# A change to a kernel

A Trainium2 kernel in raw Bass. Each change is traced through the code before it is run; then its result is given, and at the end why.

## The inputs

The reference program's inputs, by name, type and shape:

~~~text
x: float32 [6250, 256]
src: int32 [100000]
dst: int32 [100000]
edge_type_16: int32 [100000]
L0_gnn_relvectors: float32 [16, 256]
L0_gnn_w_ih: float32 [768, 256]
L0_gnn_w_hh: float32 [768, 256]
L0_gnn_b_ih: float32 [768]
L0_gnn_b_hh: float32 [768]
L0_ffn_sW1: float32 [256, 256]
L0_ffn_sb1: float32 [256]
L0_ffn_sW2: float32 [256, 128]
L0_ffn_sb2: float32 [128]
L0_ffn_sW3: float32 [128, 256]
L0_ffn_sb3: float32 [256]
L0_ffn_eW1: float32 [4, 256, 128]
L0_ffn_eb1: float32 [4, 128]
L0_ffn_eW2: float32 [4, 128, 64]
L0_ffn_eb2: float32 [4, 64]
L0_ffn_eW3: float32 [4, 64, 256]
L0_ffn_eb3: float32 [4, 256]
L0_ffn_gW: float32 [256, 4]
L0_ffn_gb: float32 [4]
L1_gnn_W: float32 [256, 256]
L1_gnn_b: float32 [256]
L1_ffn_Wr: float32 [256, 8]
L1_ffn_br: float32 [8]
L1_ffn_ln_g: float32 [8, 256]
L1_ffn_ln_b: float32 [8, 256]
L1_ffn_W1: float32 [8, 256, 1024]
L1_ffn_b1: float32 [8, 1024]
L1_ffn_W2: float32 [8, 1024, 256]
L1_ffn_b2: float32 [8, 256]
~~~

## The kernel

This version passes the check below. Parts that the changes do not touch are left out, as marked.

~~~python
from contextlib import ExitStack
import concourse.bass as bass
from concourse import mybir
F32 = mybir.dt.float32
BF16 = mybir.dt.bfloat16
I32 = mybir.dt.int32
ALU = mybir.AluOpType
ACT = mybir.ActivationFunctionType
AX = mybir.AxisListType.X
ds = bass.ds
P = 128
N = 6250
D = 256
C = D // P
NE = 100000
RELS = 16
NT = (N + P - 1) // P
NPAD = NT * P
GW = 4
GROUPS = NT // GW
W = GW * P
EP, EJ = 112, 7
# ... lines 23 to 27 left out
PARTS = 3
# ... lines 29 to 32 left out
E0 = 4
E1 = 8
TT = 256
SUB = TT // P
CAP = NPAD + TT
RW = D + 1
CREDIT = 1
LOOP = "the loop's bounds and the edge windows keep it inside"
def program(nc, a, out):
    assert NT == GROUPS * GW + 1 and EP * EJ * P >= NE
    def narrow(value, low, high):
        return nc.s_assert_within(value, low, high, skip_runtime_bounds_check_because=LOOP)
    with ExitStack() as ctx:
        def sem(name):
            return ctx.enter_context(nc.semaphore(name))
        def sb(name, shape, dt, where=None):
            return (where or ctx).enter_context(nc.sbuf_tensor(name, shape, dt))
        bank = [ctx.enter_context(nc.psum_tensor(f"bank{i}", [P, 512], F32)) for i in range(8)]
        table1 = nc.dram_tensor("table1", (NPAD, PARTS * D), BF16).ap()
        table2 = nc.dram_tensor("table2", (NPAD, PARTS * D), BF16).ap()
# ... lines 53 to 55 left out
        ident = sb("ident", [P, P], F32)
        ustrict = sb("ustrict", [P, P], F32)
        ones = sb("ones", [P, P], F32)
        eps = sb("eps", [P, 1], F32)
        zeros = sb("zeros", [P, W], F32)
        inv_deg = sb("inv_deg", [P, NT], F32)
        row_wt = sb("row_wt", [P, NT * 2], F32)
        place = sb("place", [P, NT * 2], I32)
# ... lines 64 to 66 left out
        def x_cols(first, count):
            return x_res[:, ds(first * D, count * D)]
        graph = ctx.enter_context(ExitStack())
# ... lines 70 to 72 left out
        windows = sb("windows", [1, 3 * NT], I32, graph)
        rounds = sb("rounds", [1, NT + 1], I32, graph)
        early = sb("early", [1, NT], I32, graph)
# ... lines 76 to 82 stand in the diff
        idx = sb("idx", [P, M * U], I32, graph)
        spare = sb("spare", [P, 4], F32, graph)
        h4 = sb("h4", [P, GW, D], F32, graph)
        stats = sb("stats", [P, GW, 6], F32, graph)
        mean_var = sb("mean_var", [P, GW, 2], F32, graph)
        stdev = sb("stdev", [P, GW], F32, graph)
        rstd = sb("rstd", [P, GW], F32, graph)
        part = sb("part", [P, GW, PARTS * D], BF16, graph)
        rest = sb("rest", [P, 2, 2, D], F32, graph)
        ln_mean = sb("ln_mean", [P, NT], F32, graph)
        ln_rstd = sb("ln_rstd", [P, NT], F32, graph)
        t0 = sb("t0", [P, C, W], F32, graph)
        consts_ready = sem("consts_ready")
# ... lines 96 to 100 left out
        def settled(eng):
            eng.sem_inc(waits_passed, 1)
        class Chain:
            def __init__(self, eng, name, per):
                self.eng, self.sem, self.per = eng, sem(name), per
            def begin(self, round_):
                base = round_ * self.per
                self.base, self.n = base if isinstance(base, int) else self.eng.snap(base), 0
            def link(self, instruction):
                self.n += 1
                instruction.then_inc(self.sem, 1)
                self.eng.wait_ge(self.sem, self.base + self.n)
            def end(self):
# ... lines 114 to 123 stand in the diff
                last = nc.vector.bn_aggr(mean_var[:, i, :], stats[:, i, :])
# ... lines 125 to 133 stand in the diff
            act.wait_ge(var_ready, g + 1)
            nc.scalar.activation(stdev[:, 0:w], mean_var[:, 0:w, 1], ACT.Sqrt,
                                 bias=eps[:, 0:1]).then_inc(std_ready, 1)
# ... lines 137 to 139 left out
        def wt(name, shape):
            weights[name] = sb(name, shape, F32, layer0)
            return weights[name]
# ... lines 143 to 146 left out
        sW1 = wt("sW1", [P, C, D])
        sW2 = wt("sW2", [P, C, P])
        sW3 = wt("sW3", [P, D])
# ... lines 150 to 155 stand in the diff
        bhh = wt("bhh", [P, 6])
        brz = wt("brz", [P, 4])
        b_l1 = wt("b_l1", [P, 6])
        b_l2 = wt("b_l2", [P, 3])
        b_l3 = wt("b_l3", [E0 + 1, D])
# ... lines 161 to 188 left out
        s_var = sem("s_var")
        s_std = sem("s_std")
        s_h = sem("s_h")
# ... lines 192 to 199 left out
        with nc.Block() as block:
# ... lines 201 to 278 left out
                def group(g, w):
                    ln_sqrt(act, s_var, s_std, g, w)
                    for half in range((w + 1) // 2):
                        k = min(2, w - 2 * half)
                        lo = 2 * half
                        act.wait_ge(s_h, g + 1)
                        act.wait_ge(s_left, g + CREDIT)
                        nc.scalar.activation(part[:, lo:lo + k, 0:D], h4[:, lo:lo + k, :],
                                             ACT.Copy).then_inc(s_hi, 1)
                    for half in range((w + 1) // 2):
                        k = min(2, w - 2 * half)
                        lo = 2 * half
                        act.wait_ge(s_r1, 2 * g + half + 1)
                        nc.scalar.activation(part[:, lo:lo + k, D:2 * D], rest[:, half, 0:k, :],
                                             ACT.Copy).then_inc(s_mid, 1)
                    for half in range((w + 1) // 2):
                        k = min(2, w - 2 * half)
                        lo = 2 * half
                        act.wait_ge(s_r2, 2 * g + half + 1)
                        nc.scalar.activation(part[:, lo:lo + k, 2 * D:3 * D], rest[:, half, 0:k, :],
                                             ACT.Copy).then_inc(s_lo, 1)
# ... lines 300 to 307 left out
            def _(dve):
# ... lines 309 to 335 left out
                low = bmm[0:EP, 1, :].unsqueeze(1).to_broadcast([EP, NT, EJ])
# ... lines 337 to 369 left out
                chain.link(nc.vector.tensor_scalar(rounds[:, 0:NT], windows[:, 2 * NT:3 * NT], float(M - 1), None,
                                                   ALU.add))
                chain.link(nc.vector.tensor_tensor(rounds[:, NT:NT + 1], rounds[:, NT - 1:NT],
# ... lines 373 to 378 stand in the diff
                        for j0 in range(0, blocks, 4):
                            k = min(4, blocks - j0)
                            turned += 1
# ... lines 382 to 386 left out
                chain.end()
                chain = Chain(dve, "table1_chain", 4)
                dve.wait_ge(x_loaded, 16)
# ... lines 390 to 400 stand in the diff
                        dve.wait_ge(s_hi, 2 * g + half + 1)
                        dve.wait_ge(s_lo, CREDIT + 2 * g)
                        nc.vector.tensor_tensor(rest[:, half, 0:k, :], h4[:, lo:lo + k, :],
                                                part[:, lo:lo + k, 0:D], ALU.subtract).then_inc(s_r1, 1)
                    for half in range((w + 1) // 2):
                        k, lo = min(2, w - 2 * half), 2 * half
                        dve.wait_ge(s_mid, CREDIT + 2 * g + half + 1)
                        nc.vector.tensor_tensor(rest[:, half, 0:k, :], rest[:, half, 0:k, :],
                                                part[:, lo:lo + k, D:2 * D], ALU.subtract).then_inc(s_r2, 1)
                    chain.end()
# ... lines 411 to 414 left out
            def _(pe):
                pe.wait_ge(consts_ready, 6)
# ... lines 417 to 486 left out
        def pool_rounds(pool, q, r0, r1):
            with pool.Fori(r0, r1) as r:
                for m in range(M):
                    n = pool.snap(r * M + m)
                    pool.wait_ge(q.idx_landed, n * 16 + 16)
                    pool.wait_ge(q.used, n + 1 + MH - M)
                    settled(pool)
                    for s in range(m * U, (m + 1) * U):
                        nc.gpsimd.indirect_dma_start(
                            out=rows[:, s, :], out_offset=None, in_=q.table,
                            in_offset=bass.IndirectOffsetOnAxis(idx[:, s:s + 1], axis=0)).then_inc(q.landed[m], 16)
                    if m == 0:
                        pool.wait_ge(q.landed[M - 1], r * (16 * U) + 16)
                    else:
                        pool.wait_ge(q.landed[m - 1], r * (16 * U) + 16 * U)
                    pool.sem_inc(q.rows_ready, 1)
        def pool_end(pool, q, r):
            pool.wait_ge(q.landed[M - 1], r * (16 * U) + 16)
            pool.sem_inc(q.rows_ready, 1)
        def rounds_value(eng, t, low):
            return eng.value_load(rounds[0:1, ds(t, 1)], min_val=low, max_val=NT * CHUNKS // (U * M) + 1)
        def dve_onehots(dve, q, t, late):
# ... lines 509 to 511 left out
            def block_onehots(j):
# ... lines 513 to 523 left out
                last.then_inc(q.hot, 1)
# ... lines 525 to 527 left out
                        block_onehots(j)
            else:
                with dve.Fori(0, first_blocks) as j:
# ... lines 531 to 538 stand in the diff
                pe.wait_ge(q.hot, n + 1)
                pe.wait_ge(q.rows_ready, n + M + 1)
# ... lines 541 to 560 stand in the diff
            return f
        def router_logits(f, chain, logits, w, experts):
            lg = f["lg"][:, 0:w, 0:experts]
# ... lines 564 to 567 left out
        def router_choice(f, chain, w, experts):
            def wide(v):
# ... lines 570 to 584 left out
        red4 = sb("red4", [P, GW, D + RELS], F32, layer0)
# ... lines 586 to 592 left out
        a2T = sb("a2T", [P, 3, W], F32, layer0)
        gate5 = sb("gate5", [P, GW, E1], F32, layer0)
        gT = sb("gT", [E0 + 1, W], F32, layer0)
        deg = sb("deg", [P, GW], F32, layer0)
        f0 = router_buffers("f0", layer0)
# ... lines 598 to 611 stand in the diff
            for c in range(C):
# ... lines 613 to 619 stand in the diff
            pe.wait_ge(S["hi_done"], CREDIT + 2 * g)
            pe.wait_ge(S["r1_done"], CREDIT + 2 * g)
            for c in range(C):
# ... lines 623 to 653 left out
        def pe_d2(pe, g, w):
# ... lines 655 to 667 left out
        def pe_d3(pe, g, w):
# ... lines 669 to 671 left out
            for i in range(w):
# ... lines 673 to 676 left out
                last = nc.tensor.matmul(bank[2][:, o], ones[0:1, :], gb[:, :], start=False, stop=True,
                                        skip_group_check=True)
# ... lines 679 to 690 left out
            for pair in range(2):
                pe.wait_ge(S["l1_act"], 6 * g + 4 + 2 * pair)
                for r in range(2):
                    e = 2 * pair + r
                    last = nc.tensor.matmul(bank[L2_BANKS[1 + pair]][r * 64:(r + 1) * 64, 0:n], eW2[:, e, :],
# ... lines 696 to 719 stand in the diff
            for half, lo, k in halves(w):
                for i in range(lo, lo + k):
                    o = slice((i - lo) * D, (i - lo + 1) * D)
                    for c in range(C):
# ... lines 724 to 730 stand in the diff
            for c in range(C):
                last = nc.scalar.activation(hT[:, c, 0:n], bank[c][:, 0:n], ACT.Copy)
            last.then_inc(S["hT_sb"], 1)
            act.wait_ge(S["ct_ps"], g + 1)
            nc.scalar.activation(ctT[:, 0:n], bank[2][0:RELS, 0:n], ACT.Copy).then_inc(S["ct_sb"], 1)
# ... lines 736 to 747 left out
        def act_d2(act, g, w):
# ... lines 749 to 754 left out
        def act_d3(act, g, w):
# ... lines 756 to 761 left out
            for j, b in enumerate(L2_BANKS):
                act.wait_ge(S["l2_ps"], 3 * g + j + 1)
                nc.scalar.activation(a2T[:, j, 0:n], bank[b][:, 0:n], ACT.Relu,
                                     bias=b_l2[:, j:j + 1]).then_inc(S["l2_act"], 1)
            act.wait_ge(S["lg_ready"], g + 1)
            nc.scalar.activation(f0["ex"][:, 0:w, 0:E0], f0["lg"][:, 0:w, 0:E0], ACT.Exp).then_inc(S["ex_ready"], 1)
            act.wait_ge(S["mm_ready"], g + 1)
            nc.scalar.activation(f0["e"][:, 0:w], f0["m"][:, 0:w], ACT.Exp).then_inc(S["em_ready"], 1)
        def act_d4(act, g, w):
            n = w * P
            act.wait_ge(S["gT_ps"], g + 1)
            nc.scalar.activation(gT[:, 0:n], bank[2][0:E0 + 1, 0:n], ACT.Copy).then_inc(S["gT_sb"], 1)
            ln_sqrt(act, S["x2_var"], S["x2_std"], g, w)
        def act_d5(act, g, w):
            act_turned(act, g, w, 1, 5, "h2T_ps", "h2T_sb", CREDIT)
            act.wait_ge(S["table2_out"], 16 * g + 16)
            for half, lo, k in halves(w):
# ... lines 779 to 809 stand in the diff
            last.then_inc(S["redT_sb"], 1)
            for c in range(C):
                b_in, b_hn = ((3, 4), (2, 5))[c]
                dve.wait_ge(S["hn_ps"], 2 * g + c + 1)
                dve.wait_ge(S["r_act"], 2 * g + c + 1)
                nc.vector.scalar_tensor_tensor(tT[:, c, 0:n], bank[b_hn][:, 0:n], bhh[:, 4 + c:5 + c], rT[:, c, 0:n],
                                               ALU.add, ALU.mult).then_inc(S["t1_done"], 1)
                dve.wait_ge(S["t1_done"], 2 * g + c + 1)
                dve.wait_ge(S["in_ps"], 2 * g + c + 1)
                nc.vector.tensor_tensor(tT[:, c, 0:n], tT[:, c, 0:n], bank[b_in][:, 0:n],
                                        ALU.add).then_inc(S["t2_done"], 1)
            for c in range(C):
                dve.wait_ge(S["n_act"], 2 * g + c + 1)
                chain.link(nc.vector.tensor_tensor(tT[:, c, 0:n], hT[:, c, 0:n], nT[:, c, 0:n], ALU.subtract))
                chain.link(nc.vector.tensor_tensor(tT[:, c, 0:n], tT[:, c, 0:n], zT[:, c, 0:n], ALU.mult))
                nc.vector.tensor_tensor(nT[:, c, 0:n], nT[:, c, 0:n], tT[:, c, 0:n], ALU.add).then_inc(S["hnew"], 1)
# ... lines 826 to 836 stand in the diff
            dve.wait_ge(S["ex_ready"], g + 1)
            router_choice(f0, chain, w, E0)
            m1, m2, w1, w2, e = (f0[k][:, 0:w] for k in ("m1", "m2", "w1", "w2", "e"))
            nc.vector.tensor_tensor(f0["m"][:, 0:w], m2, m1, ALU.subtract).then_inc(S["mm_ready"], 1)
            dve.wait_ge(S["em_ready"], g + 1)
# ... lines 842 to 845 left out
            wide = [v.unsqueeze(2).to_broadcast([P, w, E0]) for v in (w1, w2)]
            chain.link(nc.vector.tensor_tensor(eq1, eq1, wide[0], ALU.mult))
            chain.link(nc.vector.tensor_tensor(eq2, eq2, wide[1], ALU.mult))
            nc.vector.memset(gate5[:, 0:w, E0:E0 + 1], 1.0)
# ... lines 850 to 910 stand in the diff
            @block.gpsimd
            def _(pool):
                pool_begin(pool, q1, 0)
                total_rounds = rounds_value(pool, NT, 1)
                pool_rounds(pool, q1, 0, total_rounds)
                pool_end(pool, q1, total_rounds)
            @block.tensor
# ... lines 918 to 939 stand in the diff
        f1 = router_buffers("f1", graph)
        chosen = sb("chosen", [P, GW, E1], F32, graph)
        rank = sb("rank", [P, GW, E1], F32, graph)
        total = sb("total", [P, GW, E1], F32, graph)
# ... lines 944 to 948 left out
        q2 = Gather("g2", table2, False)
        names = ("var std xn_ready xnT_ps xnT_sb logit_ps lg_ready ex_ready chosen_ready rank_ps pos_ready "
                 "scattered").split()
        R = {n: sem("r_" + n) for n in names}
        def pe_e1(pe, g, w):
            n = w * P
            pe.wait_ge(R["xn_ready"], g + 1)
# ... lines 956 to 959 left out
            last.then_inc(R["xnT_ps"], 1)
            pe.wait_ge(R["xnT_sb"], g + 1)
            for i in range(w):
# ... lines 963 to 966 left out
                last = nc.tensor.matmul(bank[2][:, o], ones[0:1, :], br[:, :], start=False, stop=True,
                                        skip_group_check=True)
            last.then_inc(R["logit_ps"], 1)
        def pe_e2(pe, g, w):
# ... lines 971 to 977 stand in the diff
            act.wait_ge(R["xnT_ps"], g + 1)
            for c in range(C):
                last = nc.scalar.activation(t0[:, c, 0:n], bank[c][:, 0:n], ACT.Copy)
            last.then_inc(R["xnT_sb"], 1)
            act.wait_ge(R["lg_ready"], g + 1)
# ... lines 983 to 998 stand in the diff
        def dve_e2(dve, chain, g, w):
            dve.wait_ge(R["ex_ready"], g + 1)
            router_choice(f1, chain, w, E1)
# ... lines 1002 to 1015 stand in the diff
            for s_ in range(2):
                chain.link(nc.vector.tensor_tensor(eq[s_], eq[s_], rank[:, 0:w, :], ALU.mult))
                chain.link(nc.vector.tensor_reduce(pos_f[:, 0:w, s_], eq[s_], AX, ALU.add))
# ... lines 1019 to 1029 stand in the diff
            settled(pool)
            for i in range(w):
                for s_ in range(2):
# ... lines 1033 to 1039 stand in the diff
            @block.gpsimd
# ... lines 1041 to 1058 stand in the diff
            @block.tensor
# ... lines 1060 to 1069 stand in the diff
                start.begin(0)
# ... lines 1071 to 1079 stand in the diff
                start.link(nc.vector.tensor_single_scalar(tiles_i, tiles_i, TT.bit_length() - 1, ALU.arith_shift_right))
                start.link(nc.vector.memset(lists[0:1, 2 * E1:2 * E1 + 1], 0))
                for e in range(E1):
# ... lines 1083 to 1092 left out
        xs = sb("xs", [P, SUB, RW], F32, ffn)
        to = sb("to", [P, SUB], I32, ffn)
# ... lines 1095 to 1101 left out
        def expert_tiles(eng, body, before_expert=None):
# ... lines 1103 to 1111 left out
        with nc.Block() as block:
            @block.sync
            def _(sp):
                with sp.Fori(0, E1) as e:
                    rows_ = sp.value_load(lists[0:1, ds(e, 1)], min_val=0, max_val=NPAD)
                    at = narrow(rows_ + e * CAP, 0, E1 * CAP - TT)
# ... lines 1118 to 1258 left out
                def group(g, b, pair, w):
                    dve.wait_ge(y_landed[b], pair * 16 + 16)
                    for s in range(2):
                        for i in range(w):
                            t = g * GW + i
                            if s == 1 and i == 0:
                                dve.wait_ge(c_half, g + 1)
                            last = nc.vector.scalar_tensor_tensor(
                                x_cols(t, 1), y[b][:, i, s * D:(s + 1) * D], row_wt[:, ds(t * 2 + s, 1)], x_cols(t, 1),
                                ALU.mult, ALU.add)
                            if s == 1:
                                last.then_inc(c_used, 1)
                        if s == 0:
                            last.then_inc(c_half, 1)
# ... lines 1273 to 1302 left out
~~~

## The check

Each version is built for the chip and then run in the instruction-level simulator with its race detector on. The run must end, and the outputs must be finite and agree with the reference within bounds. A version can fail by a data race, a semaphore race, a deadlock, NaN or inf, wrong values, a read of memory that it has not written, or a refusal by the build. The simulator fills memory that was never written with NaN and refuses most reads of bytes that still belong to an earlier tile.

## Change 1, to the kernel above

~~~diff
--- before.py
+++ after.py
@@ -76,7 +76,7 @@
         tbase = sb("tbase", [P, NT], F32, graph)
         iota_row = sb("iota_row", [P, P], BF16, graph)
         zlhs = zeros[:, 0:P // 2].bitcast(BF16)
-        zrhs = zeros[:, 0:136].bitcast(BF16)
+        zrhs = zeros[:, 0:2 * D // 2].bitcast(BF16)
         rows = sb("rows", [P, M * U, PARTS * D], BF16, graph)
         onehot = sb("onehot", [P, MH * U, P], BF16, graph)
         typehot = sb("typehot", [P, MH * U, RELS], BF16, graph)
@@ -114,10 +114,12 @@
                 assert self.n <= self.per, self.n
                 if self.n < self.per:
                     self.eng.sem_inc(self.sem, self.per - self.n)
-        def ln_stats(dve, chain, var_ready, std_ready, g, w):
+        def first_window(g):
+            return 0 if isinstance(g, int) and g == 0 else g * GW - (GW - 1)
+        def ln_stats(dve, chain, var_ready, std_ready, g, w, w0):
             settled(dve)
             for i in range(w):
-                last = nc.vector.bn_stats(stats[:, i, :], x_cols(g * GW + i, 1))
+                last = nc.vector.bn_stats(stats[:, i, :], x_cols(w0 + i, 1))
             chain.link(last)
             settled(dve)
             for i in range(w):
@@ -125,9 +127,9 @@
             last.then_inc(var_ready, 1)
             dve.wait_ge(std_ready, g + 1)
             chain.link(nc.vector.reciprocal(rstd[:, 0:w], stdev[:, 0:w]))
-        def ln_apply(g, w):
+        def ln_apply(w0, w):
             for i in range(w):
-                last = nc.vector.tensor_scalar(h4[:, i, :], x_cols(g * GW + i, 1), mean_var[:, i, 0:1],
+                last = nc.vector.tensor_scalar(h4[:, i, :], x_cols(w0 + i, 1), mean_var[:, i, 0:1],
                                                rstd[:, i:i + 1], ALU.subtract, ALU.mult)
             return last
         def ln_sqrt(act, var_ready, std_ready, g, w):
@@ -150,6 +152,7 @@
         eW1 = wt("eW1", [P, E0, C, P])
         eW2 = wt("eW2", [P, E0, 64])
         eW3 = wt("eW3", [P, 2, D])
+        sel = wt("sel", [E0, E0 * 64])
         gW = wt("gW", [P, C, E0])
         Wr = wt("Wr", [P, C, E1])
         bih = wt("bih", [P, 6])
@@ -373,6 +376,9 @@
                                                    windows[:, 2 * NT - 1:2 * NT], ALU.add))
                 chain.link(nc.vector.tensor_single_scalar(rounds[:, :], rounds[:, :], M.bit_length() - 1,
                                                           ALU.arith_shift_right))
+                dve.wait_ge(consts_ready, 6)
+                nc.vector.tensor_copy(sel[:, :].rearrange("p (e k) -> p e k", k=64),
+                                      ident[0:E0, 0:E0].unsqueeze(2).to_broadcast([E0, E0, 64]))
                 turned = 0
                 for n, (dst, blocks) in enumerate(((wihT, 6), (whhT, 6), (gcnT, 2))):
                     for c in range(C):
@@ -390,11 +396,11 @@
                 dve.wait_ge(x_tail_loaded, 16)
                 def group(g, w):
                     chain.begin(g)
-                    ln_stats(dve, chain, s_var, s_std, g, w)
+                    ln_stats(dve, chain, s_var, s_std, g, w, g * GW)
                     nc.vector.tensor_copy(ln_mean[:, ds(g * GW, w)], mean_var[:, 0:w, 0])
                     nc.vector.tensor_copy(ln_rstd[:, ds(g * GW, w)], rstd[:, 0:w])
                     dve.wait_ge(s_mid, CREDIT + 2 * g)
-                    ln_apply(g, w).then_inc(s_h, 1)
+                    ln_apply(g * GW, w).then_inc(s_h, 1)
                     dve.wait_ge(s_h, g + 1)
                     for half in range((w + 1) // 2):
                         k, lo = min(2, w - 2 * half), 2 * half
@@ -531,8 +537,10 @@
                     block_onehots(j)
         def pe_window(pe, q, t, acc):
             first, blocks, before = window_values(pe, t)
+            wide, low = acc
             width = D + RELS if q.with_types else D
-            nc.tensor.matmul(acc[:, 0:width], zlhs, zrhs[:, 0:width], start=True, stop=False, skip_group_check=True)
+            nc.tensor.matmul(wide[:, 0:2 * D], zlhs, zrhs[:, 0:2 * D], start=True, stop=False, skip_group_check=True)
+            nc.tensor.matmul(low[:, 0:width], zlhs, zrhs[:, 0:width], start=True, stop=False, skip_group_check=True)
             with pe.Fori(0, blocks) as j:
                 n = pe.snap(before + j)
                 slot, hot_slot = ring(pe, n, M), ring(pe, n, MH)
@@ -541,20 +549,23 @@
                 for s in range(U):
                     at, hot_at = ds(narrow(slot + s, 0, M * U - 1), 1), ds(narrow(hot_slot + s, 0, MH * U - 1), 1)
                     hot = onehot[:, hot_at, :].rearrange("p a e -> p (a e)")
-                    for part_ in range(PARTS):
-                        last = nc.tensor.matmul(acc[:, 0:D], hot,
-                                                rows[:, at, part_ * D:(part_ + 1) * D].rearrange("p a d -> p (a d)"),
-                                                start=False, stop=False, skip_group_check=True)
+                    nc.tensor.matmul(wide[:, 0:2 * D], hot, rows[:, at, 0:2 * D].rearrange("p a d -> p (a d)"),
+                                     start=False, stop=False, skip_group_check=True)
+                    last = nc.tensor.matmul(low[:, 0:D], hot, rows[:, at, 2 * D:3 * D].rearrange("p a d -> p (a d)"),
+                                            start=False, stop=False, skip_group_check=True)
                     if q.with_types:
-                        last = nc.tensor.matmul(acc[:, D:width], hot, typehot[:, hot_at, :].rearrange("p a d -> p (a d)"),
+                        last = nc.tensor.matmul(low[:, D:width], hot, typehot[:, hot_at, :].rearrange("p a d -> p (a d)"),
                                                 start=False, stop=False, skip_group_check=True)
                 last.then_inc(q.used, 1)
-            nc.tensor.matmul(acc[:, 0:width], zlhs, zrhs[:, 0:width], start=False, stop=True,
+            nc.tensor.matmul(wide[:, 0:2 * D], zlhs, zrhs[:, 0:2 * D], start=False, stop=True, skip_group_check=True)
+            nc.tensor.matmul(low[:, 0:width], zlhs, zrhs[:, 0:width], start=False, stop=True,
                              skip_group_check=True).then_inc(q.done, 1)
-        def pe_windows(pe, q, g, i):
-            if not (isinstance(g, int) and g == 0 and i < 2):
-                pe.wait_ge(q.evacuated, g * GW + i - 1)
-            pe_window(pe, q, g * GW + i, bank[6 + i % 2])
+        def pe_windows(pe, q, g, i, accs):
+            t = first_window(g) + i
+            pair = len(accs) - 1 if isinstance(t, int) and t == 0 else i % len(accs)
+            if not (isinstance(t, int) and t < len(accs)):
+                pe.wait_ge(q.evacuated, t - len(accs) + 1)
+            pe_window(pe, q, t, accs[pair])
         def router_buffers(name, where):
             f = {k: sb(f"{name}_{k}", [P, GW, E1], F32, where) for k in ("lg", "ex", "p", "c", "eq1", "eq2", "p2")}
             f.update({k: sb(f"{name}_{k}", [P, GW], F32, where) for k in ("m", "m1", "m2", "i", "s", "w1", "w2", "e")})
@@ -598,14 +609,15 @@
         q1 = Gather("g1", table1, True)
         names = ("h4_ready hT_ps ct_ps ct_sb redT_ps hT_sb redT_sb r_ps z_ps in_ps hn_ps r_act z_act t1_done t2_done "
                  "n_act hnew back_ps x1_var x1_std h1_ready h1T_ps h1T_sb gate_ps l1_ps l1_act l2_ps l2_act "
-                 "lg_ready ex_ready mm_ready em_ready gates_ready gT_ps gT_sb l3_ps comb_done x2_var x2_std "
+                 "lg_ready ex_ready mm_ready em_ready gates_ready gT_ps gT_sb spread_ps gated l3_ps x2_var x2_std "
                  "h2_ready h2T_ps h2T_sb xt_ps hi_done r1_done mid_done r2_done lo_done table2_out").split()
         S = {n: sem("d_" + n) for n in names}
-        L3_BANKS = ((1, 5, 2), (3, 4, 0))
         L1_BANKS = (5, 3, 4, 0, 1, 5)
         L2_BANKS = (3, 4, 0)
         def halves(w):
             return [(half, 2 * half, min(2, w - 2 * half)) for half in range((w + 1) // 2)]
+        def per_half(w):
+            return 1 if w > 2 else 2
         def pe_d1(pe, g, w):
             n = w * P
             pe.wait_ge(S["h4_ready"], g + 1)
@@ -613,7 +625,7 @@
                 for i in range(w):
                     last = nc.tensor.transpose(bank[c][:, i * P:(i + 1) * P], h4[:, i, c * P:(c + 1) * P], ident[:, :])
             last.then_inc(S["hT_ps"], 1)
-            pe.wait_ge(q1.evacuated, g * GW + w)
+            pe.wait_ge(q1.evacuated, first_window(g) + w)
             for i in range(w):
                 last = nc.tensor.transpose(bank[2][0:RELS, i * P:(i + 1) * P], red4[:, i, D:D + RELS], ident[:, :])
             last.then_inc(S["ct_ps"], 1)
@@ -696,24 +708,31 @@
                                             a1T[:, 2 + e, 0:n], start=True, stop=True)
                 last.then_inc(S["l2_ps"], 1)
         def pe_d4(pe, g, w):
+            n = w * P
             pe.wait_ge(S["gates_ready"], g + 1)
             for i in range(w):
                 last = nc.tensor.transpose(bank[2][0:E0 + 1, i * P:(i + 1) * P], gate5[:, i, 0:E0 + 1], ident[:, :])
             last.then_inc(S["gT_ps"], 1)
             pe.wait_ge(S["gT_sb"], g + 1)
             pe.wait_ge(S["l2_act"], 3 * g + 3)
-            for i in range(w):
-                if i >= 2:
-                    pe.wait_ge(S["comb_done"], GW * g + i - 1)
-                b_s, b_02, b_13 = (bank[b] for b in L3_BANKS[i % 2])
-                o = slice(i * P, (i + 1) * P)
-                nc.tensor.matmul(b_s[:, 0:D], a2T[:, 0, o], sW3[:, :], start=True, stop=False)
-                nc.tensor.matmul(b_s[:, 0:D], gT[:, o], b_l3[:, :], start=False, stop=True)
-                for r, b in enumerate((b_02, b_13)):
+            for pair, b in enumerate((1, 5)):
+                nc.tensor.matmul(bank[b][:, 0:n], sel[:, pair * P:(pair + 1) * P], gT[0:E0, 0:n],
+                                 start=True, stop=True).then_inc(S["spread_ps"], 1)
+            for half, lo, k in halves(w):
+                for i in range(lo, lo + k):
+                    acc = bank[3 + half][:, (i - lo) * D:(i - lo + 1) * D]
+                    nc.tensor.matmul(acc, a2T[:, 0, i * P:(i + 1) * P], sW3[:, :], start=i == lo, stop=False,
+                                     skip_group_check=True)
+                    nc.tensor.matmul(acc, gT[:, i * P:(i + 1) * P], b_l3[:, :], start=False, stop=False,
+                                     skip_group_check=True)
+            pe.wait_ge(S["gated"], 2 * g + 2)
+            for half, lo, k in halves(w):
+                for i in range(lo, lo + k):
+                    acc = bank[3 + half][:, (i - lo) * D:(i - lo + 1) * D]
                     for pair in range(2):
-                        last = nc.tensor.matmul(b[:, pair * D:(pair + 1) * D], a2T[r * 64:(r + 1) * 64, 1 + pair, o],
-                                                eW3[r * 64:(r + 1) * 64, pair, :], start=True, stop=True)
-                last.then_inc(S["l3_ps"], 1)
+                        last = nc.tensor.matmul(acc, a2T[:, 1 + pair, i * P:(i + 1) * P], eW3[:, pair, :],
+                                                start=False, stop=pair == 1, skip_group_check=True)
+                last.then_inc(S["l3_ps"], per_half(w))
         def pe_d5(pe, g, w):
             turn(g, w, 1, 5, "h2_ready", "h2T_ps", pe)
             pe.wait_ge(S["h2T_sb"], g + 1)
@@ -724,7 +743,7 @@
                         nc.tensor.matmul(bank[3 + half][:, o], t0[:, c, i * P:(i + 1) * P], gcnT[:, c, :],
                                          start=c == 0, stop=False)
                     last = nc.tensor.matmul(bank[3 + half][:, o], ones[0:1, :], gcn_b[:, :], start=False, stop=True)
-                last.then_inc(S["xt_ps"], 1)
+                last.then_inc(S["xt_ps"], per_half(w))
         def act_d1(act, g, w):
             n = w * P
             act.wait_ge(S["hT_ps"], g + 1)
@@ -779,31 +798,32 @@
                 act.wait_ge(S["xt_ps"], 2 * g + half + 1)
                 nc.scalar.activation(part[:, lo:lo + k, 0:D],
                                      bank[3 + half][:, 0:k * D].rearrange("p (t d) -> p t d", d=D),
-                                     ACT.Copy).then_inc(S["hi_done"], 1)
+                                     ACT.Copy).then_inc(S["hi_done"], per_half(w))
             for half, lo, k in halves(w):
                 act.wait_ge(S["r1_done"], CREDIT + 2 * g + half + 1)
                 nc.scalar.activation(part[:, lo:lo + k, D:2 * D], rest[:, half, 0:k, :],
-                                     ACT.Copy).then_inc(S["mid_done"], 1)
+                                     ACT.Copy).then_inc(S["mid_done"], per_half(w))
             for half, lo, k in halves(w):
                 act.wait_ge(S["r2_done"], 2 * g + half + 1)
                 nc.scalar.activation(part[:, lo:lo + k, 2 * D:3 * D], rest[:, half, 0:k, :],
-                                     ACT.Copy).then_inc(S["lo_done"], 1)
-            act.wait_ge(S["lo_done"], CREDIT + 2 * g + len(halves(w)))
-            act.dma_start(table2[ds(g * W, w * P), :].rearrange("(t p) d -> p t d", p=P),
+                                     ACT.Copy).then_inc(S["lo_done"], per_half(w))
+            act.wait_ge(S["lo_done"], CREDIT + 2 * g + 2)
+            act.dma_start(table2[ds(first_window(g) * P, w * P), :].rearrange("(t p) d -> p t d", p=P),
                           part[:, 0:w, :]).then_inc(S["table2_out"], 16)
+        def normalised(dve, g, w):
+            dve.wait_ge(S["h2T_ps"], CREDIT + g)
+            for i in range(w):
+                t = first_window(g) + i
+                last = nc.vector.tensor_scalar(h4[:, i, :], x_cols(t, 1), ln_mean[:, ds(t, 1)], ln_rstd[:, ds(t, 1)],
+                                               ALU.subtract, ALU.mult)
+            last.then_inc(S["h4_ready"], 1)
         def dve_d1(dve, chain, g, w):
             n = w * P
             chain.begin(g)
-            dve.wait_ge(S["h2T_ps"], CREDIT + g)
-            for i in range(w):
-                t = g * GW + i
-                last = nc.vector.tensor_scalar(h4[:, i, :], x_cols(t, 1), ln_mean[:, ds(t, 1)], ln_rstd[:, ds(t, 1)],
-                                               ALU.subtract, ALU.mult)
-            last.then_inc(S["h4_ready"], 1)
-            dve.wait_ge(q1.evacuated, g * GW + w)
+            dve.wait_ge(q1.evacuated, first_window(g) + w)
             chain.link(nc.vector.tensor_reduce(deg[:, 0:w], red4[:, 0:w, D:D + RELS], AX, ALU.add))
             chain.link(nc.vector.tensor_scalar(deg[:, 0:w], deg[:, 0:w], 1.0, None, ALU.add))
-            nc.vector.reciprocal(inv_deg[:, ds(g * GW, w)], deg[:, 0:w])
+            nc.vector.reciprocal(inv_deg[:, ds(first_window(g), w)], deg[:, 0:w])
             dve.wait_ge(S["redT_ps"], g + 1)
             for c in range(C):
                 last = nc.vector.tensor_copy(redT[:, c, 0:n], bank[3 + c][:, 0:n])
@@ -826,11 +846,11 @@
         def dve_d2(dve, chain, g, w):
             dve.wait_ge(S["back_ps"], g + 1)
             for half, lo, k in halves(w):
-                xs = x_cols(g * GW + lo, k)
+                xs = x_cols(first_window(g) + lo, k)
                 last = nc.vector.tensor_tensor(xs, xs, bank[3 + half][:, 0:k * D], ALU.add)
             chain.link(last)
-            ln_stats(dve, chain, S["x1_var"], S["x1_std"], g, w)
-            ln_apply(g, w).then_inc(S["h1_ready"], 1)
+            ln_stats(dve, chain, S["x1_var"], S["x1_std"], g, w, first_window(g))
+            ln_apply(first_window(g), w).then_inc(S["h1_ready"], 1)
         def dve_d3(dve, chain, g, w):
             dve.wait_ge(S["gate_ps"], g + 1)
             router_logits(f0, chain, bank[2][:, 0:w * E0], w, E0).then_inc(S["lg_ready"], 1)
@@ -850,61 +870,70 @@
             chain.link(nc.vector.tensor_tensor(gate5[:, 0:w, 0:E0], eq1, eq2, ALU.add))
             dve.sem_inc(S["gates_ready"], 1)
         def dve_d4(dve, chain, g, w):
-            for i in range(w):
-                dve.wait_ge(S["l3_ps"], GW * g + i + 1)
-                b_s, b_02, b_13 = (bank[b] for b in L3_BANKS[i % 2])
-                xs = x_cols(g * GW + i, 1)
-                chain.link(nc.vector.tensor_tensor(xs, xs, b_s[:, 0:D], ALU.add))
-                for e in range(E0):
-                    b = (b_02, b_13)[e % 2][:, (e // 2) * D:(e // 2 + 1) * D]
-                    last = nc.vector.scalar_tensor_tensor(xs, b, gate5[:, i, e:e + 1], xs, ALU.mult, ALU.add)
-                    if e < E0 - 1:
-                        chain.link(last)
-                last.then_inc(S["comb_done"], 1)
-                if w < GW:
-                    dve.sem_inc(S["comb_done"], GW - w)
-            dve.wait_ge(S["comb_done"], GW * g + GW)
-            ln_stats(dve, chain, S["x2_var"], S["x2_std"], g, w)
-            ln_apply(g, w).then_inc(S["h2_ready"], 1)
+            dve.wait_ge(S["l2_act"], 3 * g + 3)
+            for pair, b in enumerate((1, 5)):
+                dve.wait_ge(S["spread_ps"], 2 * g + pair + 1)
+                hidden = a2T[:, 1 + pair, 0:w * P]
+                nc.vector.tensor_tensor(hidden, hidden, bank[b][:, 0:w * P], ALU.mult).then_inc(S["gated"], 1)
+            for half, lo, k in halves(w):
+                dve.wait_ge(S["l3_ps"], 2 * g + half + 1)
+                xs = x_cols(first_window(g) + lo, k)
+                last = nc.vector.tensor_tensor(xs, xs, bank[3 + half][:, 0:k * D], ALU.add)
+            chain.link(last)
+            ln_stats(dve, chain, S["x2_var"], S["x2_std"], g, w, first_window(g))
+            ln_apply(first_window(g), w).then_inc(S["h2_ready"], 1)
         def dve_d5(dve, chain, g, w):
+            if not (isinstance(g, int) and g == GROUPS):
+                normalised(dve, g + 1, GW)
             for half, lo, k in halves(w):
                 dve.wait_ge(S["hi_done"], CREDIT + 2 * g + half + 1)
                 dve.wait_ge(S["lo_done"], CREDIT + 2 * g)
                 nc.vector.tensor_tensor(rest[:, half, 0:k, :], bank[3 + half][:, 0:k * D].rearrange("p (t d) -> p t d", d=D),
-                                        part[:, lo:lo + k, 0:D], ALU.subtract).then_inc(S["r1_done"], 1)
+                                        part[:, lo:lo + k, 0:D], ALU.subtract).then_inc(S["r1_done"], per_half(w))
             for half, lo, k in halves(w):
                 dve.wait_ge(S["mid_done"], 2 * g + half + 1)
                 nc.vector.tensor_tensor(rest[:, half, 0:k, :], rest[:, half, 0:k, :],
-                                        part[:, lo:lo + k, D:2 * D], ALU.subtract).then_inc(S["r2_done"], 1)
+                                        part[:, lo:lo + k, D:2 * D], ALU.subtract).then_inc(S["r2_done"], per_half(w))
             chain.end()
+        sum_chain = [None, None]
         def evacuate1(dve, g, i):
-            t = g * GW + i
+            t = first_window(g) + i
+            sums = sum_chain[0]
+            sums.begin(t)
             if not (isinstance(g, int) and g == 0):
                 dve.wait_ge(S["redT_ps"], g)
             dve.wait_ge(q1.done, t + 1)
-            nc.vector.tensor_copy(red4[:, i, :], bank[6 + i % 2][:, 0:D + RELS]).then_inc(q1.evacuated, 1)
-        def run_graph(eng, gather, steps):
+            sums.link(nc.vector.tensor_copy(red4[:, i, :], bank[7][:, 0:D + RELS]))
+            for part_ in range(2):
+                last = nc.vector.tensor_tensor(red4[:, i, 0:D], red4[:, i, 0:D], bank[6][:, part_ * D:(part_ + 1) * D],
+                                               ALU.add)
+                if part_ == 0:
+                    sums.link(last)
+            last.then_inc(q1.evacuated, 1)
+        def run_graph(gather, steps, eng):
+            gather(0, 0)
             for i in range(GW):
-                gather(0, i)
-            with eng.Fori(1, GROUPS) as g:
+                steps[i](0, 1)
+                gather(1, i)
+            steps[GW](0, 1)
+            with eng.Fori(2, GROUPS + 1) as g:
                 for i in range(GW):
                     steps[i](g - 1, GW)
                     gather(g, i)
                 steps[GW](g - 1, GW)
             for i in range(GW + 1):
-                steps[i](GROUPS - 1, GW)
-                if i == 0:
-                    gather(GROUPS, 0)
-            for i in range(GW + 1):
-                steps[i](GROUPS, 1)
+                steps[i](GROUPS, GW)
         def dve_gather(dve, q, evacuate):
             def gather(g, i):
-                t = g * GW + i
+                t = first_window(g) + i
                 if isinstance(t, int) and t == 0:
                     dve_onehots(dve, q, 0, False)
                 dve_onehots(dve, q, t, True)
-                if not (isinstance(t, int) and t == NT - 1):
+                if i < GW - 1 or isinstance(t, int):
                     dve_onehots(dve, q, t + 1, False)
+                else:
+                    with dve.If(t + 1 < NT):
+                        dve_onehots(dve, q, narrow(t + 1, 0, NT - 1), False)
                 evacuate(dve, g, i)
             return gather
         with nc.Block() as block:
@@ -918,22 +947,24 @@
             def _(pe):
                 pe.sem_inc(q1.used, MH)
                 pe.sem_inc(S["h2T_ps"], CREDIT)
-                run_graph(pe, lambda g, i: pe_windows(pe, q1, g, i),
-                          [lambda g, w, f=f: f(pe, g, w) for f in (pe_d1, pe_d2, pe_d3, pe_d4, pe_d5)])
+                run_graph(lambda g, i: pe_windows(pe, q1, g, i, ((bank[6], bank[7]),)),
+                          [lambda g, w, f=f: f(pe, g, w) for f in (pe_d1, pe_d2, pe_d3, pe_d4, pe_d5)], pe)
             @block.scalar
             def _(act):
                 act.sem_inc(S["hi_done"], CREDIT)
                 act.sem_inc(S["lo_done"], CREDIT)
                 act.dma_start(spare[:, 1:2], zeros[:, 0:1], allow_slow_non_contiguous=True).then_inc(S["table2_out"], 16)
-                run_graph(act, lambda g, i: None,
-                          [lambda g, w, f=f: f(act, g, w) for f in (act_d1, act_d2, act_d3, act_d4, act_d5)])
+                run_graph(lambda g, i: None,
+                          [lambda g, w, f=f: f(act, g, w) for f in (act_d1, act_d2, act_d3, act_d4, act_d5)], act)
                 act.wait_ge(S["table2_out"], 16 * (GROUPS + 2))
             @block.vector
             def _(dve):
                 chain = Chain(dve, "layer0_chain", 64)
+                sum_chain[0] = Chain(dve, "g1_sum_chain", 2)
                 dve.sem_inc(S["r1_done"], CREDIT)
-                run_graph(dve, dve_gather(dve, q1, evacuate1),
-                          [lambda g, w, f=f: f(dve, chain, g, w) for f in (dve_d1, dve_d2, dve_d3, dve_d4, dve_d5)])
+                normalised(dve, 0, 1)
+                run_graph(dve_gather(dve, q1, evacuate1),
+                          [lambda g, w, f=f: f(dve, chain, g, w) for f in (dve_d1, dve_d2, dve_d3, dve_d4, dve_d5)], dve)
             @block.sync
             def _(sp):
                 sp_indices(sp, q1)
@@ -971,7 +1002,7 @@
             flat = chosen[:, 0:w, :].rearrange("p t e -> p (t e)")
             pe.wait_ge(R["chosen_ready"], g + 1)
             nc.tensor.matmul(bank[3][:, 0:w * E1], ustrict[:, :], flat, start=True, stop=True)
-            nc.tensor.matmul(bank[4][:, 0:w * E1], ones[:, :], flat, start=True, stop=True).then_inc(R["rank_ps"], 1)
+            nc.tensor.matmul(bank[2][:, W // 2:W // 2 + w * E1], ones[:, :], flat, start=True, stop=True).then_inc(R["rank_ps"], 1)
         def act_e1(act, g, w):
             n = w * P
             ln_sqrt(act, R["var"], R["std"], g, w)
@@ -983,16 +1014,16 @@
             nc.scalar.activation(f1["ex"][:, 0:w, :], f1["lg"][:, 0:w, :], ACT.Exp).then_inc(R["ex_ready"], 1)
         def dve_e1(dve, chain, g, w):
             chain.begin(g)
-            dve.wait_ge(q2.evacuated, g * GW + w)
-            ln_stats(dve, chain, R["var"], R["std"], g, w)
-            dve.wait_ge(R["scattered"], ROWS_SCATTERED * g + 16)
+            dve.wait_ge(q2.evacuated, first_window(g) + w)
+            ln_stats(dve, chain, R["var"], R["std"], g, w, first_window(g))
+            dve.wait_ge(R["scattered"], 16 * 2 * first_window(g) + 16)
             for i in range(w):
-                t = g * GW + i
+                t = first_window(g) + i
                 for s_ in range(2):
                     nc.vector.tensor_scalar(xr[:, i, s_, 0:D], x_cols(t, 1), mean_var[:, i, 0:1], rstd[:, i:i + 1],
                                             ALU.subtract, ALU.mult)
             last = nc.vector.tensor_copy(xr[:, 0:w, :, D:RW].bitcast(I32),
-                                         place[:, ds(g * GW * 2, w * 2)].rearrange("p (t s a) -> p t s a", s=2, a=1))
+                                         place[:, ds(first_window(g) * 2, w * 2)].rearrange("p (t s a) -> p t s a", s=2, a=1))
             last.then_inc(R["xn_ready"], 1)
             dve.wait_ge(R["logit_ps"], g + 1)
             router_logits(f1, chain, bank[2][:, 0:w * E1], w, E1).then_inc(R["lg_ready"], 1)
@@ -1002,14 +1033,14 @@
             m1, m2, s = (f1[k][:, 0:w] for k in ("m1", "m2", "s"))
             chain.link(nc.vector.tensor_tensor(s, m1, m2, ALU.add))
             chain.link(nc.vector.reciprocal(s, s))
-            wts = row_wt[:, ds(g * GW * 2, w * 2)].rearrange("p (t s) -> p t s", s=2)
+            wts = row_wt[:, ds(first_window(g) * 2, w * 2)].rearrange("p (t s) -> p t s", s=2)
             nc.vector.tensor_tensor(wts[:, :, 0], m1, s, ALU.mult)
             nc.vector.tensor_tensor(wts[:, :, 1], m2, s, ALU.mult)
             eq = [f1[k][:, 0:w, :] for k in ("eq1", "eq2")]
             nc.vector.tensor_tensor(chosen[:, 0:w, :], eq[0], eq[1], ALU.add).then_inc(R["chosen_ready"], 1)
             dve.wait_ge(R["rank_ps"], g + 1)
             nc.vector.tensor_copy(rank[:, 0:w, :], bank[3][:, 0:w * E1].rearrange("p (t e) -> p t e", e=E1))
-            chain.link(nc.vector.tensor_copy(total[:, 0:w, :], bank[4][:, 0:w * E1].rearrange("p (t e) -> p t e", e=E1)))
+            chain.link(nc.vector.tensor_copy(total[:, 0:w, :], bank[2][:, W // 2:W // 2 + w * E1].rearrange("p (t e) -> p t e", e=E1)))
             for i in range(w):
                 nc.vector.tensor_tensor(rank[:, i, :], rank[:, i, :], count[:, :], ALU.add)
                 chain.link(nc.vector.tensor_tensor(count[:, :], count[:, :], total[:, i, :], ALU.add))
@@ -1019,11 +1050,21 @@
             flat = pos_f[:, 0:w, :].rearrange("p t s -> p (t s)")
             nc.vector.tensor_copy(pos[:, 0:2 * w], flat).then_inc(R["pos_ready"], 1)
             chain.end()
+        window_sum = sb("window_sum", [P, D], F32, graph)
         def evacuate2(dve, g, i):
-            t = g * GW + i
+            t = first_window(g) + i
+            sums = sum_chain[1]
+            sums.begin(t)
+            wide, low = (bank[6], bank[7]) if isinstance(t, int) and t == 0 or i % 2 == 1 else (bank[4], bank[5])
             dve.wait_ge(q2.done, t + 1)
+            if not (isinstance(t, int) and t == 0):
+                dve.wait_ge(q2.evacuated, t)
+            sums.link(nc.vector.tensor_copy(window_sum[:, :], low[:, 0:D]))
+            for part_ in range(2):
+                sums.link(nc.vector.tensor_tensor(window_sum[:, :], window_sum[:, :], wide[:, part_ * D:(part_ + 1) * D],
+                                                  ALU.add))
             xs = x_cols(t, 1)
-            nc.vector.scalar_tensor_tensor(xs, bank[6 + i % 2][:, 0:D], inv_deg[:, ds(t, 1)], xs,
+            nc.vector.scalar_tensor_tensor(xs, window_sum[:, :], inv_deg[:, ds(t, 1)], xs,
                                            ALU.mult, ALU.add).then_inc(q2.evacuated, 1)
         def scatter(pool, g, w):
             pool.wait_ge(R["pos_ready"], g + 1)
@@ -1033,7 +1074,6 @@
                     nc.gpsimd.indirect_dma_start(
                         out=routed, out_offset=bass.IndirectOffsetOnAxis(pos[:, 2 * i + s_:2 * i + s_ + 1], axis=0),
                         in_=xr[:, i, s_, :], in_offset=None).then_inc(R["scattered"], 16)
-        ROWS_SCATTERED = 16 * 2 * GW
         def nothing(g, w):
             return None
         with nc.Block() as block:
@@ -1041,18 +1081,22 @@
             def _(pool):
                 pool.dma_start(spare[:, 3:4], zeros[:, 0:1], allow_slow_non_contiguous=True).then_inc(R["scattered"], 16)
                 pool_begin(pool, q2, 2)
-                pool_rounds(pool, q2, 0, rounds_value(pool, GW, 1))
-                with pool.Fori(1, GROUPS) as g:
-                    pool_rounds(pool, q2, rounds_value(pool, g * GW, 1), rounds_value(pool, g * GW + GW, 2))
-                    scatter(pool, g - 1, GW)
-                done_rounds = rounds_value(pool, NT - 1, 1)
-                total_rounds = rounds_value(pool, NT, 1)
-                with pool.If(total_rounds > done_rounds):
-                    pool_rounds(pool, q2, done_rounds, total_rounds)
-                pool_end(pool, q2, total_rounds)
-                scatter(pool, GROUPS - 1, GW)
-                scatter(pool, GROUPS, 1)
-                pool.wait_ge(R["scattered"], ROWS_SCATTERED * GROUPS + 16 * 3)
+                pool_rounds(pool, q2, 0, rounds_value(pool, 1, 1))
+                def rounds_between(t0_, t1):
+                    r0, r1 = rounds_value(pool, t0_, 1), rounds_value(pool, t1, 1)
+                    with pool.If(r1 > r0):
+                        pool_rounds(pool, q2, r0, r1)
+                def group(g, w):
+                    t = first_window(g)
+                    rounds_between(t, t + 2)
+                    scatter(pool, g - 1, w)
+                    rounds_between(t + 2, t + GW)
+                group(1, 1)
+                with pool.Fori(2, GROUPS + 1) as g:
+                    group(g, GW)
+                pool_end(pool, q2, rounds_value(pool, NT, 1))
+                scatter(pool, GROUPS, GW)
+                pool.wait_ge(R["scattered"], 16 * 2 * NT + 16)
             @block.sync
             def _(sp):
                 sp_indices(sp, q2)
@@ -1060,10 +1104,10 @@
             def _(pe):
                 pe.sem_inc(q2.used, MH)
                 steps = [lambda g, w: pe_e1(pe, g, w), lambda g, w: pe_e2(pe, g, w), nothing, nothing, nothing]
-                run_graph(pe, lambda g, i: pe_windows(pe, q2, g, i), steps)
+                run_graph(lambda g, i: pe_windows(pe, q2, g, i, ((bank[4], bank[5]), (bank[6], bank[7]))), steps, pe)
             @block.scalar
             def _(act):
-                run_graph(act, lambda g, i: None, [lambda g, w: act_e1(act, g, w), nothing, nothing, nothing, nothing])
+                run_graph(lambda g, i: None, [lambda g, w: act_e1(act, g, w), nothing, nothing, nothing, nothing], act)
             @block.vector
             def _(dve):
                 start = Chain(dve, "count_chain", 32)
@@ -1071,9 +1115,10 @@
                 start.link(nc.vector.tensor_scalar(region[:, :], ts_idx[:, 0, :], float(CAP), None, ALU.mult))
                 start.link(nc.vector.tensor_copy(count[:, :], region[:, :]))
                 chain = Chain(dve, "layer1_chain", 64)
-                run_graph(dve, dve_gather(dve, q2, evacuate2),
+                sum_chain[1] = Chain(dve, "g2_sum_chain", 3)
+                run_graph(dve_gather(dve, q2, evacuate2),
                           [lambda g, w: dve_e1(dve, chain, g, w), lambda g, w: dve_e2(dve, chain, g, w),
-                           nothing, nothing, nothing])
+                           nothing, nothing, nothing], dve)
                 rows_i, tiles_i = lists[0:1, 0:E1], lists[0:1, E1:2 * E1]
                 start.link(nc.vector.tensor_tensor(rows_i, count[0:1, :], region[0:1, :], ALU.subtract))
                 start.link(nc.vector.tensor_scalar(tiles_i, rows_i, float(TT - 1), float(TT), ALU.add, ALU.max))
~~~

### Trace

**Step 1. Inventory, in the diff's order.**
- `zrhs` grows from 272 to 512 bf16 columns of `zeros`.
- `first_window(g)`: group 0 is window 0, and group g starts at 4g-3. `ln_stats` and `ln_apply` take `w0`.
- `sel` [4, 256] is added and filled by DVE from `ident` after `consts_ready`.
- `pe_window` accumulates in two banks: `wide` (512 columns) and `low` (parts 2, types). `pe_windows` takes bank pairs.
- Semaphores: `comb_done` goes, `spread_ps` and `gated` come. `per_half(w)` increments by 2 when w is 1.
- `pe_d4`/`dve_d4`: gates are spread into banks 1 and 5, `a2T` is multiplied in place, and the sum forms in banks 3 and 4.
- `normalised` moves from d1 to before the loop and into `dve_d5`, for group g+1.
- `evacuate1` adds three PSUM pieces into `red4` over `sum_chain[0]`. `run_graph` puts the short group first.
- Layer 1: `total` moves to `bank[2]` columns 256 on; banks 4 to 7 take the windows; `evacuate2` uses `window_sum`; pool rounds and scatters are reordered.

**Step 2. Window numbering.** NT = 49, GROUPS = 12. Group 0 holds window 0, group 1 holds 1 to 4, group 2 holds 5 to 8, group 12 holds 45 to 48. `run_graph` does `gather(0,0)`, then steps of 0 with `gather(1,i)`, then g = 2..12 with steps of g-1, then steps of 12. Every window and every group comes once. `pe_d1` waits for `first_window(g) + w`: 1, 5, 9, ..., 49, which are exactly the windows evacuated by then. The largest `x_cols` index is 48.

**Step 3. `pe_window` operands.** `zeros` has 512 fp32 columns, so 0:256 bitcast gives 512 bf16. `wide[:, 0:512]` is one whole bank and the moving operand is 512 wide, both at the limit and legal. `start=True` on each bank clears its bits before the data. `low` holds 256 + 16 = 272 columns. Does closing only `low` with `q.done` cover `wide`? The Trainium skill's TensorE page says that matmuls complete in program order, so yes.

**Step 4. Layer 0 bank reuse.** The single pair gives the wait `q.evacuated >= t` for t >= 1. `evacuate1` reads `bank[7]` with a linked copy, then both halves of `bank[6]`; the last add increments `q1.evacuated`. Links per window: 2, equal to `per`, so the missing `end()` loses nothing. The write to `red4` waits for `redT_ps >= g`, set by `pe_d1(g-1)` after its `red4` transposes.

Could one pair deadlock? DVE does late one-hots of t, early ones of t+1, then evacuates t. Of the one-hots, PE needs only those of t to finish t. The early part would block only if it needed slots freed by window t+1 itself; the count in `early` is left out.

**Step 5. The tail of one-hots.** For t = 48 the register path runs `with dve.If(t + 1 < NT)`, false, so window 49 is not touched. At t = 4 (int) window 5 is prepared, and the loop starts at t = 5.

**Step 6. `normalised` early.** `dve_d5(g)` waits `h2T_ps >= CREDIT + g + 1`, met when PE's turn of group g has read `h4`. Then `h4` is overwritten for g+1. `h4_ready` counts 1, 2, ..., 13, and `pe_d1(g)` waits g+1. Does earlier `h4_ready` let PE overwrite a bank still read? `pe_d1(g+1)` follows `pe_d5(g)`, which waits `h2T_sb` (bank 1); bank 0 was cleared by `l2_act >= 3g+3`. Banks 3 and 4 are held by the printed waits on `hi_done` and `r1_done`. Closed.

**Step 7. `d4` values.** `sel` row e is one at columns 64e to 64e+63, so pair p yields partitions r*64+k with the gate of expert 2p+r. The l2 matmul writes expert `e = 2 * pair + r` to the same partitions of its bank, from which ACT's Relu writes `a2T[:, 1 + pair]`, and `eW3[:, pair, :]` had been sliced by the same r. Summing over K = 128 adds both experts. The product is the same.

Start flags: i = lo clears the whole bank; i = lo+1 finds clear bits and overwrites; later matmuls accumulate, as the skill's PSUM page describes. No other `start=True` in banks 3 or 4 falls between.

**Step 8. `d4` ordering.** Banks 1 and 5 were L1 outputs; PE waited `l1_act >= 6g+6` for pair 1 before l2. Banks 3 and 4 are freed by `l2_act`. DVE multiplies after `l2_act` and `spread_ps`, PE reads after `gated >= 2g+2`. The next ACT write to `a2T` needs `l2_ps` of g+1, which PE issues after that. PE stays inside step d4 until DVE's d4, and DVE's earlier gather is independent of it, so no cycle. `sel` is written in an earlier block under `consts_ready`; whether the `weights` dictionary is walked for loads is left out.

**Step 9. Counts at w = 1.** `l3_ps`, `xt_ps`, `hi_done`, `mid_done`, `lo_done`, `r1_done`, `r2_done` each gain 2 per group: one half adds 2, or two halves add 1. With CREDIT 1, group 0 ends `hi_done` at 3, and group 1 half 0 waits 1+2+1 = 4. Consistent. `table2_out` ends at 16 + 13*16 = 224 = 16*14.

Is `then_inc(..., 2)` on an engine instruction legal? The Trainium skill's overview says that compute semaphores increment by 1, which may be a rule or a habit. The printed code has `sem_inc` of larger amounts, but no printed engine `then_inc` above 1. This stays an open risk of refusal.

**Step 10. Layer 1 banks.** Window 0 uses (6,7); t = 1 (4,5); t = 2 (6,7); t = 5 with i = 0 (4,5). `evacuate2` chooses identically. PE waits `evacuated >= t-1`, window t-2. `window_sum` is guarded by `q2.evacuated >= t`, and 3 links equal `per`. `total` in `bank[2]` is written after `chosen_ready`, which follows DVE's logits read. The next logits wait on `xn_ready`, after DVE's linked read of `total`.

**Step 11. Pool.** `scattered` thresholds: g = 0: 16; g = 1: 48; g = 2: 176; final 32*49+16 = 1584, matching 16 + 49*32. Group g issues rounds through window t+1, then `scatter(g-1)`, which needs `dve_e2(g-1)`, which follows window t. The last block of window t is signalled by a later block, and rounds through t+1 supply one. Blocks of t+1 need PE past `pe_e2(g-1)`, which needs no scatter of g-1; `dve_e1(g-1)` needs only `scatter(g-2)`, issued one group before. No cycle. The index t+GW peaks at 49 in `rounds` of 50 columns. `xr` and `pos` are rewritten only after `scattered`.

**Step 12. Weighing.** No printed line yields a race, a stall or a wrong value. Open matters are the increment of 2, unseen group-0 counts, and SBUF growth of about 1 KiB in each scope, whose total cannot be formed. The riskiest new access is the in-place `a2T` product between ACT and PE, closed by `pe.wait_ge(S["gated"], 2 * g + 2)`. The forecast is a pass.

Verdict before the run: it passes the check (chance of passing: 77 in 100).

### Result

The version passed the check.

## Why change 1 passed

A near version failed with a semaphore race:

~~~text
SemaphoreRace: DVE (I-3789) waits for semaphore $177 d_l3_ps >= 1, which can be met by PE (I-1399) (incremented it to 1) and also by PE (I-1400) (incremented it to 2): on hardware the wait may pass after either.
~~~

From that version to this one (the hunks that bear on the fault; 4 others are left out):

~~~diff
--- before.py
+++ after.py
@@ -617,8 +617,6 @@
         def halves(w):
             return [(half, 2 * half, min(2, w - 2 * half)) for half in range((w + 1) // 2)]
-        def level(eng, w, *names_):
-            if w <= 2:
-                for name in names_:
-                    eng.sem_inc(S[name], 1)
+        def per_half(w):
+            return 1 if w > 2 else 2
         def pe_d1(pe, g, w):
             n = w * P
@@ -735,6 +733,5 @@
                         last = nc.tensor.matmul(acc, a2T[:, 1 + pair, i * P:(i + 1) * P], eW3[:, pair, :],
                                                 start=False, stop=pair == 1, skip_group_check=True)
-                last.then_inc(S["l3_ps"], 1)
-            level(pe, w, "l3_ps")
+                last.then_inc(S["l3_ps"], per_half(w))
         def pe_d5(pe, g, w):
             turn(g, w, 1, 5, "h2_ready", "h2T_ps", pe)
~~~

The easiest break was the one-window group 0, which has a single half while the thresholds of the per-half semaphores advance by 2 per group. `last.then_inc(S["l3_ps"], per_half(w))` puts the full 2 on the closing matmul. DVE waits `2 * g + half + 1` = 1, and only that completion, 0 to 2, meets it. Group 1 then waits 3 and 4, one half each.

The near version put 1 on the matmul and then `eng.sem_inc(S[name], 1)` through `level(pe, w, "l3_ps")`. Its message gives DVE (I-3789) waiting `d_l3_ps >= 1`, met by PE (I-1399) or PE (I-1400); likely the matmul and the separate increment.

The deciding rule comes from the message: two increments must not both be able to meet one wait when neither is ordered after the other or after the wait. The Trainium skill's PSUM page gives the chip side: an increment executed by the sequencer is not ordered after the matmul's completion, so DVE could read `bank[3]` early (not run on a chip).

The old kernel paired an instruction's increment with `dve.sem_inc(S["comb_done"], GW - w)`. There the short group's only wait on it, `GW * g + GW`, needed both parts.

The trace in hindsight. Step 9 decided it: it recounted the doubled increments, 3 then 4 for `hi_done`, and 224 for `table2_out`. It checked totals only; it never asked which increment can meet a wait for 1, the point on which the near version failed. Its open doubt, whether an engine `then_inc` of 2 is accepted, is settled for the build and simulator, not for a chip. The SBUF doubt is settled too: the build found space. Step 4's one-hot argument, Step 8's `weights` remark and Step 11's claim that rounds through t+1 supply a later block rested on left-out lines.

To carry over. When a short group must advance a semaphore by the full group's count, check that every increment a wait does not count is ordered after that wait or after the increments it counts, as it is here with the full count carried by the instruction whose result is awaited.
